# A change to a kernel

A Trainium2 kernel in raw Bass. Each change is traced through the code before it is run; then its result is given, and at the end why.

## The inputs

The reference program's inputs, by name, type and shape:

~~~text
L0_attn_x: float32 [2, 2048, 128]
L0_attn_W_in: float32 [642, 128]
L0_attn_conv_w: float32 [384, 1, 4]
L0_attn_conv_b: float32 [384]
L0_attn_A_log: float32 [2]
L0_attn_dt_bias: float32 [2]
L0_attn_D_skip: float32 [2]
L0_attn_W_out: float32 [128, 256]
L0_ffn_w_gate: float32 [128, 8]
L0_ffn_w_noise: float32 [128, 8]
L0_ffn_Wd: float32 [8, 128, 64]
L0_ffn_bd: float32 [8, 64]
L0_ffn_Wu: float32 [8, 64, 128]
L0_ffn_bu: float32 [8, 128]
L1_attn_W_q: float32 [128, 128]
L1_ffn_router_w: float32 [8, 128]
L1_ffn_w1: float32 [8, 512, 128]
L1_ffn_b1: float32 [8, 512]
L1_ffn_w2: float32 [8, 128, 512]
L1_ffn_b2: float32 [8, 128]
~~~

## The kernel

This version passes the check below. Parts that the changes do not touch are left out, as marked.

~~~python
from contextlib import ExitStack
import concourse.bass as bass
from concourse import mybir
F32 = mybir.dt.float32
F32R = mybir.dt.float32r
I32 = mybir.dt.int32
U32 = mybir.dt.uint32
ALU = mybir.AluOpType
ACT = mybir.ActivationFunctionType
AX = mybir.AxisListType
P = 128
TILE = 512
CH = TILE // P
NT = 8
NB = 2
NCHUNK = NT * CH
H = 2
N = 64
TAPS = 4
HIST = TAPS - 1
NE = 8
M0 = 4
FT = 4
EPS = 1e-5
SERIES = 9
T = NT // NB * TILE
TC = T // P
BLK = 512
NCAP = T // BLK
NBK = 2 * T // BLK + NE - 1
BIAS = FT + 1
ROW = P + 2
NROW = NE * NCAP + NBK - NE
C_ID, C_TRI, C_ONE, C_REV = 0, P, 2 * P, 3 * P
C_CAP = C_REV + NE
C_STEP = C_CAP + NE
C_J = C_STEP + NCAP
C_E = C_J + NBK
C_TOK = C_E + NE
C_COLS = C_TOK + TC
class Steps:
    def __init__(self, sem, per):
        self.sem, self.per = sem, per
    def begin(self, t, k=0):
        self.base, self.k = t * self.per, k
    def inc(self, ins):
        ins.then_inc(self.sem, 1)
        self.k += 1
    def wait(self, eng, back=0):
        eng.wait_ge(self.sem, self.base + self.k - back)
    def then(self, eng, op, *args, **named):
        if self.k:
            self.wait(eng)
        self.inc(op(*args, **named))
    def end(self):
        assert self.k == self.per, (self.sem, self.k, self.per)
def weave(*parts):
    parts = list(parts)
    while parts:
        for p in list(parts):
            if next(p, parts) is parts:
                parts.remove(p)
def advance(part, n):
    for _ in range(n):
        next(part, None)
SPLIT, FRONT, SSD, MOE, TAIL = range(5)
PE_ROUND = (
# ... lines 68 to 76 left out
ACT_ROUND = (
# ... lines 78 to 86 left out
DVE_ROUND = (
# ... lines 88 to 96 left out
POOL_ROUND = (
# ... lines 98 to 106 left out
URGENT = ((MOE, 11), (SSD, 0), (SSD, 1), (SSD, 2), (SSD, 3), (SSD, 4), (SSD, 5), (SSD, 6), (TAIL, 1))
QA = 0
QS = QA + 13
def rounds(do, after_first):
    for i in range(NT + 3):
        do(i, i % 2)
        if i == 0:
            after_first()
def in_round(table, i, b, stages):
    for group in table:
        calls = []
        for stage, k, behind in group:
            t = i - behind
            if not 0 <= t < NT:
                continue
            if stages[stage] is not None:
                calls.append((stages[stage], t, (b + behind) % 2, k))
        yield calls
def build_kernel(nc, x, xT, W_inT, conv_w, conv_b, A_log, dt_bias, D_skip, W_outT, w_gate, WdT, bd,
                 Wu, bu, Wq, router_wT, w1T, w2T, bias, const, sel, pad, out, wd, xs_d, ys_d):
    ctx = ExitStack()
    with ctx:
        def sb(name, shape, dt=F32):
            return ctx.enter_context(nc.sbuf_tensor(name, shape, dt))
        def bank(name):
            return ctx.enter_context(nc.psum_tensor(name, [P, 512], F32))
        def sem(name):
            return ctx.enter_context(nc.semaphore(name))
# ... lines 135 to 167 left out
        K_DT, K_DA, K_CS, K_REST, K_TOT = range(5)
# ... lines 169 to 175 left out
        BC = [sb(f"BC{b}", [P, TILE]) for b in range(NB)]
# ... lines 177 to 181 left out
        E = sb("E", [P, H, CH, P])
# ... lines 183 to 185 left out
        M = E
# ... lines 187 to 199 left out
        G = [sb(f"G{b}", [P, P]) for b in range(NB)]
# ... lines 201 to 212 left out
        KR = [sb(f"KR{b}", [P, P + NE]) for b in range(NB)]
# ... lines 214 to 219 left out
        LEAD = TC // 2
# ... lines 221 to 230 left out
        bmul = sb("bmul", [P, NBK, BIAS, NE])
        bsel = [sb(f"bsel{b}", [P, NBK, BIAS]) for b in range(NB)]
        sched = [sb(f"sched{b}", [P, 2, NBK], I32) for b in range(NB)]
        xg = [sb(f"xg{b}", [P, CH, ROW]) for b in range(2)]
        stage = [sb(f"stage{b}", [P, 4, TILE], F32R) for b in range(2)]
        RH, RU, RY, RD, LAG = 4, 3, 6, 8, 2
        did, didf = [sb(f"did{b}", [P, CH], U32) for b in range(RD)], sb("didf", [P, CH])
        xe_hi, xe_lo = [wst[:, b, :] for b in range(2)], [wst[:, 2 + b, :] for b in range(2)]
        h1 = [acc[:, 0, :], acc[:, 1, :], raw[:, 0, 0:TILE], raw[:, 1, 0:TILE]]
        h1_hi = [x_hi[0][:], x_hi[1][:], Win_hi[:, 0:TILE], sb("h1_hi3", [P, TILE], F32R)[:]]
        h1_lo = [x_lo[0][:], x_lo[1][:], Win_lo[:, 0:TILE], sb("h1_lo3", [P, TILE], F32R)[:]]
        yT = [dAU[:, b, :, :].rearrange("p c q -> p (c q)") for b in range(2)]
        ysb = [E[:, b, :, :] for b in range(2)] + [v[:, h, :].rearrange("p (c q) -> p c q", c=CH)
                                                 for v in z2 for h in range(H)]
        yl = [v.rearrange("p k (c q) -> p k c q", c=CH) for v in
              (xs[0][:, :, :], xs[1][:, :, :], h0[:, 0:2, :], h0[:, 2:4, :])]
        o_sb = [xdt[:, b, :, :] for b in range(2)] + [v[:] for v in x1]
        ps = [bank(f"ps{i}") for i in range(8)]
        ps4 = [p[:, :].rearrange("p (c q) -> p c q", c=CH) for p in ps]
        up_bank, down_bank = (0, 1, 3), (2, 6)
        LATE = NT - 2
        s_first = sem("s_first")
        s_in0 = sem("s_in0")
        s_prep0 = sem("s_prep0")
        s_in = sem("s_in")
        s_wraw, s_x = sem("s_wraw"), sem("s_x")
        s_prep = sem("s_prep")
        s_wd0, s_wd = sem("s_wd0"), sem("s_wd")
        s_whi, s_w = sem("s_whi"), sem("s_w")
        s_p0 = {e: sem(f"s_p0_{e}") for e in ("pe", "act", "dve")}
        s_absv = sem("s_absv")
        s_p0chain = sem("s_p0chain")
        s_xhi, s_xlo = sem("s_xhi"), sem("s_xlo")
        s_cur, s_dAU = sem("s_cur"), sem("s_dAU")
        s_proj = sem("s_proj")
        s_hist, s_raw, s_zt = sem("s_hist"), sem("s_raw"), sem("s_zt")
        s_tap = Steps(sem("s_tap"), 9)
        s_th = sem("s_th")
        s_conv = sem("s_conv")
        s_z = sem("s_z")
        s_C0 = sem("s_C0")
        s_scan = sem("s_scan")
        s_ssd = sem("s_ssd")
        S_TX0, S_ROW0, S_TX1, S_ROW1, S_TB, S_SC, S_INC0, S_INC1, S_Y0, S_Y1 = range(1, 11)
        s_cs = sem("s_cs")
        s_exp, s_mask, s_Cs = sem("s_exp"), sem("s_mask"), sem("s_Cs")
        s_xdt, s_Bw, s_M = sem("s_xdt"), sem("s_Bw"), sem("s_M")
        s_state = Steps(sem("s_state"), 1 + CH * H)
        s_yd, s_yg = sem("s_yd"), sem("s_yg")
        s_ln = {k: (Steps(sem(f"s_{k}"), (2 * CH if k == "ln4" else 1) + CH + (CH - 1)),
                    sem(f"s_{k}v"), sem(f"s_{k}r")) for k in ("ln1", "ln2", "ln4")}
        s_norm = {k: sem(f"s_{k}n") for k in ("ln1", "ln2", "ln4")}
        s_moe = sem("s_moe")
        E_XT, E_LG, E_H0, E_H1, E_H2, E_H3, E_GT, E_B0, E_B1, E_B2, E_B3 = range(1, 12)
        s_moeO = sem("s_moeO")
        s_moeA = sem("s_moeA")
        A_XT, A_H0, A_H1, A_H2, A_H3, A_GT = range(1, 7)
        s_moeD = sem("s_moeD")
        D_LG, D_B0, D_B1, D_B2, D_B3 = range(1, 6)
        s_tail = sem("s_tail")
        s_x2T, s_G = sem("s_x2T"), sem("s_G")
        s_x1hi, s_x1lo = sem("s_x1hi"), sem("s_x1lo")
        s_ra, s_raexp = Steps(sem("s_ra"), 19), sem("s_rae")
        s_pad, s_wst = sem("s_pad"), sem("s_wst")
        s_rwc = sem("s_rwc")
        s_KIp, s_Gr, s_KI = sem("s_KIp"), sem("s_Gr"), sem("s_KI")
        s_pre, s_pev = sem("s_pre"), sem("s_pev")
        s_ln3, s_ln3v, s_ln3r, s_ln3n = Steps(sem("s_ln3"), 3), sem("s_ln3v"), sem("s_ln3r"), sem("s_ln3n")
        s_lg = sem("s_lg")
        s_rb, s_rbexp = Steps(sem("s_rb"), 48), sem("s_rbe")
        s_rank = sem("s_rank")
        s_scat = sem("s_scat")
        s_xg = [sem(f"s_xg{b}") for b in range(2)]
        s_stage = [sem(f"s_stage{b}") for b in range(2)]
        s_did0, s_did = sem("s_did0"), sem("s_did")
        s_xt, s_xehi, s_xelo = sem("s_xt"), sem("s_xehi"), sem("s_xelo")
        s_up, s_relu, s_hhi, s_hlo, s_down = (sem(n) for n in
                                              ("s_up", "s_relu", "s_hhi", "s_hlo", "s_down"))
        s_yT, s_yt, s_ysb = sem("s_yT"), sem("s_yt"), sem("s_ysb")
        s_ysc = [sem(f"s_ysc{b}") for b in range(RY)]
        s_yl = [sem(f"s_yl{b}") for b in range(4)]
        s_out = [sem(f"s_out{b}") for b in range(4)]
        block = ctx.enter_context(nc.Block())
        R_EXP2, R_GZ, R_SUM, R_POS, R_SCHED = 12, 13, 23, 29, 45
        def mm3(pe, dst, a_hi, a_lo, b_hi, b_lo, start=True, stop=True):
            pe.matmul(dst, a_hi, b_hi, start=start, stop=False)
            pe.matmul(dst, a_hi, b_lo, start=False, stop=False)
            return pe.matmul(dst, a_lo, b_hi, start=False, stop=stop)
        @block.sync
        def _(sp_):
            sp_.dma_start(Win_sb, W_inT).then_inc(s_first, 16)
            sp_.dma_start(xT_sb[:, 0:1, :], xT[:, 0:1, :]).then_inc(s_first, 16)
            sp_.dma_start(convw_sb[:], conv_w).then_inc(s_first, 16)
            sp_.dma_start(convb_sb[:], conv_b).then_inc(s_first, 16)
            sp_.dma_start(xT_sb[:, 1:4, :], xT[:, 1:4, :]).then_inc(s_in0, 16)
            sp_.dma_start(const_sb[:], const).then_inc(s_in0, 16)
            sp_.dma_start(small_sb[:, 0, :], A_log).then_inc(s_in0, 16)
            sp_.dma_start(small_sb[:, 1, :], dt_bias).then_inc(s_in0, 16)
            sp_.dma_start(small_sb[:, 2, :], D_skip).then_inc(s_in0, 16)
            sp_.dma_start(xT_sb[:, 4:8, :], xT[:, 4:8, :]).then_inc(s_in0, 16)
            for dst, src in ((Wout_sb, W_outT), (wgate_sb, w_gate), (bd_sb, bd), (Wu_sb, Wu),
                             (bu_sb, bu), (Wq_sb, Wq), (rw_sb, router_wT), (btab, bias)):
                sp_.dma_start(dst[:], src).then_inc(s_in, 16)
            sp_.dma_start(Wd_sb, WdT).then_inc(s_in, 16)
            sp_.dma_start(sel_sb, sel).then_inc(s_in, 16)
            def keep(t):
                sp_.wait_ge(s_w, 2 * (t + 1))
                sp_.dma_start(wd[t, :, :], wst[:, :, :].rearrange("p k q -> p (k q)").bitcast(F32)).then_inc(s_wst, 16)
            def tile(t, b):
                if t >= 1:
                    keep(t - 1)
                sp_.dma_start(wraw[:, 0, :], w1T[:, t * TILE:(t + 1) * TILE]).then_inc(s_wraw, 16)
                sp_.dma_start(wraw[:, 1, :], w2T[:, t * TILE:(t + 1) * TILE]).then_inc(s_wraw, 16)
                sp_.wait_ge(s_conv, 3 * t + 1)
                if t >= 1:
                    sp_.wait_ge(s_ssd, 10 * (t - 1) + S_SC)
                    sp_.wait_ge(s_Cs, 2 * t)
                sp_.dma_start(C0[b][:], BC[b][N:2 * N, :]).then_inc(s_C0, 16)
                if t >= 1:
                    sp_.wait_ge(s_ln["ln1"][0].sem, s_ln["ln1"][0].per * (t - 1) + 1)
                sp_.dma_start(x_sb[:], x[:, CH * t:CH * (t + 1), :]).then_inc(s_x, 16)
            for t in range(NT):
                tile(t, t % NB)
                lo, hi = t % 4 * NROW // 4 * BLK, (t % 4 + 1) * NROW // 4 * BLK
                sp_.dma_start(xs_d[t // 4][lo:hi, :], pad[lo:hi, :]).then_inc(s_pad, 16)
            keep(NT - 1)
            sp_.wait_ge(s_wst, 16 * NT)
            def load_x(n):
                b, j = divmod(n, NBK)
                if j == 0:
                    sp_.wait_ge(s_rb.sem, s_rb.per * b + R_SCHED)
                    sp_.wait_ge(s_scat, 16 * 2 * TC * (b + 1))
                row = sp_.value_load(sched[b][0:1, 0, j:j + 1], min_val=0, max_val=NROW - 1)
                if n >= 2:
                    sp_.wait_ge(s_xt, n - 1)
                    sp_.wait_ge(s_did, n - 1)
                sp_.dma_start(xg[n % 2][:], xs_d[b].rearrange("(n p c) r -> n p c r", p=P, c=CH)[bass.ds(row, 1), :, :, :]
                              .rearrange("o p c r -> (o p) c r")).then_inc(s_xg[n % 2], 16)
            def load_w(n):
                b, j = divmod(n, NBK)
                e = sp_.value_load(sched[b][0:1, 1, j:j + 1], min_val=0, max_val=NE - 1)
                if n >= 2:
                    sp_.wait_ge(s_down, FT * (n - 1))
                sp_.dma_start(stage[n % 2][:, :, :].rearrange("p k q -> p (k q)").bitcast(F32),
                              wd[bass.ds(e, 1), :, :].rearrange("o p q -> (o p) q")).then_inc(s_stage[n % 2], 16)
            def back(u):
                b, i = divmod(u, NT // NB)
                sp_.wait_ge(s_yg, 2 * NT)
                for k in range(RY):
                    sp_.wait_ge(s_ysc[k], 16 * CH * (((b + 1) * NBK + RY - 1 - k) // RY))
                if u >= 4:
                    sp_.wait_ge(s_ln["ln4"][0].sem, s_ln["ln4"][0].per * (u - 4) + 2 * CH)
                sp_.dma_start(yl[u % 4], ys_d[b][0:2 * T, :].rearrange("(s p c) q -> p s c q", s=2, p=P)
                              [:, :, CH * i:CH * (i + 1), :]).then_inc(s_yl[u % 4], 16)
            def store(u):
                sp_.wait_ge(s_norm["ln4"], u + 1)
                sp_.dma_start(out[:, CH * u:CH * (u + 1), :], o_sb[u % 4]).then_inc(s_out[u % 4], 16)
# ... lines 388 to 410 left out
        LN_RES = 1
# ... lines 412 to 430 left out
        def ln_pool(pool, k, t):
            bn, mv, rstd = stats[k]
            L, r, per = nc.gpsimd, s_ln[k][2], 4
            pool.wait_ge(s_ln[k][1], t + 1)
            if t >= 1:
                pool.wait_ge(s_norm[k], t)
            L.tensor_scalar(rstd[:], mv[:, :, 1], EPS, None, ALU.add).then_inc(r, 1)
            L.tensor_scalar(shift[k][:], mv[:, :, 0], -1.0, None, ALU.mult).then_inc(r, 1)
            pool.wait_ge(r, per * t + 1)
            L.tensor_tensor(rstd[:], rstd[:], half[:], ALU.pow).then_inc(r, 1)
            pool.wait_ge(r, per * t + 3)
            L.tensor_tensor(shift[k][:], shift[k][:], rstd[:], ALU.mult).then_inc(r, 1)
        def ln_act(act, k, t, x):
            act.wait_ge(s_ln[k][2], 4 * (t + 1))
            for c in range(CH):
                ins = nc.scalar.activation(x[:, c, :], x[:, c, :], ACT.Identity,
                                           scale=stats[k][2][:, c:c + 1], bias=shift[k][:, c:c + 1])
            ins.then_inc(s_norm[k], 1)
        def over_e(v, n=CH):
            return v[:, :].unsqueeze(2).to_broadcast([P, n, NE])
        def over_c(v, n=CH):
            return v.unsqueeze(1).to_broadcast([P, n, NE])
        def router_dve(dve, t, logits, emptied):
            st = s_ra
            lg, m1, m2, key, kmax, oh1, oh2, d, e2, g, tot = route
            V = nc.vector
            st.begin(t)
            V.tensor_copy(lg[:], logits).then_inc(emptied, 1)
            dve.wait_ge(emptied, 5 * t + D_LG)
            st.then(dve, V.tensor_reduce, m1[:], lg[:], AX.X, ALU.max)
            yield
            def first_of(src, m, oh):
                st.then(dve, V.tensor_tensor, key[:], src[:], over_e(m), ALU.is_equal)
                yield
                st.then(dve, V.tensor_tensor, key[:], key[:], over_c(rev), ALU.mult)
                yield
                st.then(dve, V.tensor_reduce, kmax[:], key[:], AX.X, ALU.max)
                yield
                st.then(dve, V.tensor_tensor, oh[:], key[:], over_e(kmax), ALU.is_equal)
                yield
# ... lines 471 to 473 left out
            yield
            st.then(dve, V.tensor_reduce, m2[:], g[:], AX.X, ALU.max)
            yield
            yield from first_of(g, m2, oh2)
# ... lines 478 to 496 left out
        def router_act(act, t):
            act.wait_ge(s_ra.sem, s_ra.per * t + 12)
            nc.scalar.activation(route[8][:], route[7][:], ACT.Exp).then_inc(s_raexp, 1)
        def sorter_dve(dve, b, psr):
            st, V = s_rb, nc.vector
            st.begin(b)
            dve.wait_ge(s_lg, TC // 2 * (b + 1))
            st.inc(V.tensor_reduce(m1[:], lg[:], AX.X, ALU.max))
            yield
            kmax = x3[b][:, :, P]
            def first_of(src, m, at, oh):
                st.then(dve, V.tensor_tensor, key[:], src[:], over_e(m, TC), ALU.is_equal)
                yield
                st.then(dve, V.tensor_tensor, key[:], key[:], over_c(rev, TC), ALU.mult)
                yield
                st.then(dve, V.tensor_reduce, at, key[:], AX.X, ALU.max)
                yield
                st.then(dve, V.tensor_tensor, oh[:], key[:], at.unsqueeze(2).to_broadcast([P, TC, NE]),
                        ALU.is_equal)
                yield
# ... lines 517 to 519 left out
            yield
            st.then(dve, V.tensor_reduce, m2[:], gz[:], AX.X, ALU.max)
            yield
            yield from first_of(gz, m2, km[:, :], oh2)
# ... lines 524 to 539 left out
            def shifted(v, n):
                return v[:, LEAD - n:LEAD + TC - n, :]
# ... lines 542 to 595 left out
            yield
            st.then(dve, V.tensor_reduce, bsel[b][:], bmul[:], AX.X, ALU.add)
            yield
            st.end()
        def sorter_act(act, b):
            act.wait_ge(s_rb.sem, s_rb.per * b + R_EXP2)
            nc.scalar.activation(e2[:], dd[:], ACT.Exp).then_inc(s_rbexp, 1)
            act.wait_ge(s_rb.sem, s_rb.per * b + R_GZ)
            nc.scalar.activation(gz[:], gz[:], ACT.Exp).then_inc(s_rbexp, 1)
        @block.tensor
        def _(pe):
# ... lines 607 to 752 left out
            def tail(t, b, k):
                if k == 1:
# ... lines 755 to 766 left out
                    if t >= LATE:
# ... lines 768 to 770 left out
                        mm.then_inc(s_tail, 1)
            def attention(b, bank, part):
                if part == 0:
                    pe.wait_ge(s_G, NT // NB * (b + 1))
                    pe.wait_ge(s_x2T, NT // NB * (b + 1))
                    if b == 0:
                        pe.wait_ge(s_z, 2 * NT)
                    else:
                        pe.wait_ge(s_moeD, 5 * NT)
                    pe.wait_ge(s_prep, 1)
                    pe.matmul(bank[:, 0:P], Wq_sb[:], G[b][:], start=True, stop=True)
                    pe.matmul(bank[:, P:P + NE], G[b][:], rwc[:], start=True, stop=True).then_inc(s_KIp, 1)
                else:
                    pe.wait_ge(s_Gr, b + 1)
                    pe.matmul(bank[:, P + NE:P + 2 * NE], Wq_sb[:], Gr[:], start=True, stop=True
                              ).then_inc(s_KIp, 1)
            def half(g, bank, lag):
                b, i = divmod(g, TC // 2)
                if i < lag:
                    pe.wait_ge(s_KI, b + 1)
                else:
                    pe.wait_ge(s_pev, g + 1 - lag)
                for k in range(2):
                    c = 2 * i + k
                    u = NT // NB * b + c // CH
                    mm = pe.matmul(bank[:, k * (P + NE):(k + 1) * (P + NE)],
                                   x2T[:, u, (c % CH) * P:(c % CH + 1) * P], KR[b][:], start=True, stop=True)
                mm.then_inc(s_pre, 1)
            def ranks(b, bank):
                pe.wait_ge(s_rb.sem, s_rb.per * b + R_SUM)
                pe.wait_ge(s_pev, TC // 2 * (b + 1))
                rows = bank[:, 0:TC * NE]
                pe.matmul(rows, tri, sumA[:, LEAD:, :].rearrange("p c e -> p (c e)"), start=True, stop=False)
                pe.matmul(rows, ones, sumC[:, LEAD - 1:LEAD + TC - 1, :].rearrange("p c e -> p (c e)"),
                          start=False, stop=True)
                pe.matmul(bank[:, TC * NE:(TC + 1) * NE], ones, sumC[:, LEAD + TC - 1, :], start=True, stop=True
                          ).then_inc(s_rank, 1)
            def turn_x(n):
                pe.wait_ge(s_xg[n % 2], 16 * (n // 2 + 1))
                if n == 0:
                    pe.wait_ge(s_x2T, LATE)
                    pe.wait_ge(s_ln["ln1"][0].sem, s_ln["ln1"][0].per * NT)
                else:
                    pe.wait_ge(s_xehi, n)
                    pe.wait_ge(s_xelo, n)
                for c in range(CH):
                    mm = pe.transpose(ps4[4][:, c, :], xg[n % 2][:, c, 0:P], ident)
                mm.then_inc(s_xt, 1)
            def turn_y(n):
                pe.wait_ge(s_yT, n + 1)
                if n == 0:
                    pe.wait_ge(s_x2T, NT)
                else:
                    pe.wait_ge(s_ysb, n)
                for c in range(CH):
                    mm = pe.transpose(ps4[5][:, c, :], yT[n % 2][:, c * P:(c + 1) * P], ident)
                mm.then_inc(s_yt, 1)
            def up(q):
                n, f = divmod(q, FT)
                if f == 0:
                    pe.wait_ge(s_xehi, n + 1)
                    pe.wait_ge(s_xelo, n + 1)
                    pe.wait_ge(s_stage[n % 2], 16 * (n // 2 + 1))
                if q == 0:
                    pe.wait_ge(s_rb.sem, s_rb.per)
                    pe.wait_ge(s_Bw, 2 * NT)
                if q >= RU:
                    pe.wait_ge(s_hhi, q + 1 - RU)
                r, st = slice(f * P, (f + 1) * P), stage[n % 2]
                mm3(pe, ps[up_bank[q % RU]][:, :], st[:, 0, r], st[:, 1, r], xe_hi[n % 2], xe_lo[n % 2]
                    ).then_inc(s_up, 1)
            def down(q):
                n, f = divmod(q, FT)
                pe.wait_ge(s_hhi, q + 1)
                if f == 0:
                    if n == 0:
                        pe.wait_ge(s_G, LATE)
                        pe.wait_ge(s_state.sem, s_state.per * NT)
                    elif n == 1:
                        pe.wait_ge(s_moeD, 5 * NT)
                    else:
                        pe.wait_ge(s_yT, n - 1)
                r, st, i, dst = slice(f * P, (f + 1) * P), stage[n % 2], q % RH, ps[down_bank[n % 2]][:, :]
                pe.matmul(dst, st[:, 2, r], h1_hi[i], start=f == 0, stop=False)
                pe.matmul(dst, st[:, 3, r], h1_hi[i], start=False, stop=False)
                pe.wait_ge(s_hlo, q + 1)
                pe.matmul(dst, st[:, 2, r], h1_lo[i], start=False, stop=f == FT - 1).then_inc(s_down, 1)
            def experts(b):
                first, last = NBK * FT * b, NBK * FT * (b + 1)
                turn_x(NBK * b)
                turn_x(NBK * b + 1)
                up(first)
                up(first + 1)
                for q in range(first, last):
                    n, f = divmod(q, FT)
                    if q + LAG < last:
                        up(q + LAG)
                    if f == 1 and n + 2 < NBK * (b + 1):
                        turn_x(n + 2)
                    if q == QA:
                        attention(1, ps[7], 0)
                    if q == QA + 1:
                        attention(1, ps[7], 1)
                    if QA + 2 <= q < QA + 2 + TC // 2:
                        half(TC // 2 + q - QA - 2, ps[7], 1)
                    down(q)
                    if f == 2 and n > NBK * b:
                        turn_y(n - 1)
                    if q == QS + 3:
                        ranks(1, ps[7])
                turn_y(NBK * (b + 1) - 1)
            def ahead(i, g):
                if (i, g) in ((NT - 1, 6), (NT - 1, 7)):
                    attention(0, ps[0], g - 6)
                if i == NT and g < 4:
                    for k in (0, 1):
                        half(2 * g + k, ps[k], 2)
                if (i, g) == (NT, 7):
                    ranks(0, ps[0])
            def round_(i, b):
                for g, calls in enumerate(in_round(PE_ROUND, i, b, (None, front, ssd, moe, tail))):
                    for f, *a in calls:
                        f(*a)
                    ahead(i, g)
            def time_steps():
                pe.wait_ge(s_in0, 16 * 6)
                for n in range(NCHUNK):
                    mm = pe.matmul(ps[7][:, n * H:(n + 1) * H], xT_sb[:, n // CH, (n % CH) * P:(n % CH + 1) * P],
                                   Win_sb[:, 640:642], start=True, stop=True)
                mm.then_inc(s_p0["pe"], 1)
                pe.wait_ge(s_in, 16 * 10)
                pe.matmul(ps[4][:, 0:NE], ones, rw_sb[:], start=True, stop=True).then_inc(s_rwc, 1)
                pe.wait_ge(s_p0["dve"], 1)
                flat = dA[:, :, :].rearrange("p n h -> p (n h)")
                pe.matmul(ps[6][:, 0:H * NCHUNK], tri, flat, start=True, stop=True)
                pe.matmul(ps[5][:, 0:H * NCHUNK], ones, flat, start=True, stop=True).then_inc(s_p0["pe"], 1)
# ... lines 907 to 913 left out
        def _(act):
            S = nc.scalar
            def split(t, b, k):
                if t == 1 and k == 0:
                    return
                if t >= 2:
                    act.wait_ge(s_proj, 5 * (t - 1))
                S.activation(x_hi[b][:], xT_sb[:, t, :],
                             ACT.Copy).then_inc(s_xhi, 1)
                if t >= 1:
                    act.wait_ge(s_tap.sem, s_tap.per * t)
                    act.wait_ge(s_hist, 2 * t)
                S.activation(raw[:, :, 0:HIST], hist0[:] if t % (NT // NB) == 0 else hist[1 - b][:, :, :], ACT.Copy
                             ).then_inc(s_hist, 1)
            def front(t, b, k):
                if k < 3:
# ... lines 930 to 932 left out
                    S.activation(acc[:, k, :], ps[(b + k) % 2][:, :], ACT.Identity,
                                 scale=convw_sb[:, k, HIST:TAPS], bias=convb_sb[:, k:k + 1])
                    S.activation(raw[:, k, HIST:], ps[(b + k) % 2][:, :], ACT.Copy).then_inc(s_raw, 1)
                elif k < 5:
# ... lines 937 to 961 left out
            def ssd(t, b, k):
                if k < H:
# ... lines 964 to 968 left out
                    for c in range(CH):
                        ins = S.activation(E[:, k, c, :], ps4[(2, 5)[k]][:, c, :], ACT.Relu, scale=-1.0,
                                           bias=cur[b][:, c, k, K_CS:K_CS + 1])
                    ins.then_inc(s_cs, 1)
                    S.activation(Cs[:, k, :], ps[(2, 5)[k]][0:N, :], ACT.Exp)
                    act.wait_ge(s_cs, 2 * t + k + 1)
                    S.activation(E[:, k, :, :], E[:, k, :, :], ACT.Exp, scale=-1.0).then_inc(s_exp, 1)
            A, B = ps[6], ps[7]
            def moe(t, b, k):
                if k == 0:
                    ln_act(act, "ln1", t, x1[b])
                elif k == 1:
                    act.wait_ge(s_moe, 11 * t + E_XT)
                    if t >= 1:
                        act.wait_ge(s_moe, 11 * (t - 1) + E_H3)
                        act.wait_ge(s_x1lo, t)
                    S.activation(x1T[:], A[:, :], ACT.Copy).then_inc(s_moeA, 1)
                    S.activation(x1T_hi[:], A[:, :], ACT.Copy).then_inc(s_x1hi, 1)
                elif k in (3, 4):
                    for m in (0, 1) if k == 3 else (2, 3):
                        act.wait_ge(s_moe, 11 * t + E_H0 + m)
                        if m == 0 and t >= 1:
                            act.wait_ge(s_moeO, t)
                        S.activation(h0[:, m, :], (A if m % 2 == 0 else B)[:, :], ACT.Relu,
                                     bias=bd_sb[:, m:m + 1]).then_inc(s_moeA, 1)
                elif k == 5:
                    router_act(act, t)
                elif k == 6:
                    act.wait_ge(s_moe, 11 * t + E_GT)
                    S.activation(gT[:], A[0:2 * NE, :], ACT.Copy).then_inc(s_moeA, 1)
            def tail(t, b, k):
                if k == 0:
                    ln_act(act, "ln2", t, x2)
                else:
                    act.wait_ge(s_tail, 2 * t + (1 if t < LATE else 2))
                    S.activation(x2T[:, t, :], ps[4 if t < LATE else 5][:, :], ACT.Copy).then_inc(s_x2T, 1)
            def keep(g, bank):
                act.wait_ge(s_pre, g + 1)
                if g >= 4:
                    act.wait_ge(s_lg, g - 3)
                    act.wait_ge(s_ln3n, g - 3)
                S.activation(xp[:, g % 4, :, :], bank[:, 0:2 * (P + NE)].rearrange("p (k q) -> p k q", k=2),
                             ACT.Copy).then_inc(s_pev, 1)
            def norm(g):
                b, i = divmod(g, TC // 2)
                act.wait_ge(s_ln3r, 4 * (g + 1))
                act.wait_ge(s_pev, g + 1)
                for k in range(2):
                    at = slice(2 * g + k, 2 * g + k + 1)
                    ins = S.activation(x3[b][:, 2 * i + k, 0:P], xp[:, g % 4, k, 0:P], ACT.Identity,
                                       scale=rstd3[:, at], bias=shift3[:, at])
                ins.then_inc(s_ln3n, 1)
            def split_x(n):
                act.wait_ge(s_xt, n + 1)
                if n == 0:
                    act.wait_ge(s_wst, 16 * NT)
                if n >= 2:
                    act.wait_ge(s_up, FT * (n - 1))
                S.activation(xe_hi[n % 2], ps[4][:, :], ACT.Copy).then_inc(s_xehi, 1)
            def out_y(n):
                b, j = divmod(n, NBK)
                act.wait_ge(s_down, FT * (n + 1))
                if n >= 2:
                    act.wait_ge(s_yt, n - 1)
                S.activation(yT[n % 2], ps[down_bank[n % 2]][:, :], ACT.Identity, bias=bsel[b][:, j, FT:FT + 1]
                             ).then_inc(s_yT, 1)
            def experts(b):
                first, last = NBK * FT * b, NBK * FT * (b + 1)
                split_x(NBK * b)
                split_x(NBK * b + 1)
                for q in range(first, last):
                    n, f = divmod(q, FT)
                    j = n - NBK * b
                    bank = ps[up_bank[q % RU]]
                    if q == first:
                        act.wait_ge(s_rb.sem, s_rb.per * (b + 1))
                        act.wait_ge(s_conv, 3 * NT)
                    act.wait_ge(s_up, q + 1)
                    if q >= RH:
                        act.wait_ge(s_hlo, q + 1 - RH)
                    S.activation(h1[q % RH], bank[:, :], ACT.Relu, bias=bsel[b][:, j, f:f + 1]
                                 ).then_inc(s_relu, 1)
                    if q >= RH:
                        act.wait_ge(s_down, q + 1 - RH)
                    S.activation(h1_hi[q % RH], bank[:, :], ACT.Relu, bias=bsel[b][:, j, f:f + 1]
                                 ).then_inc(s_hhi, 1)
                    if f == 0 and j >= 1:
                        out_y(n - 1)
                    if f == 2 and j + 2 < NBK:
                        split_x(n + 2)
                    if QA + 2 <= q < QA + 2 + TC // 2:
                        keep(TC // 2 + q - QA - 2, ps[7])
                    if q == QS + 1:
                        sorter_act(act, 1)
                    u, at = divmod(n - NBK - 8, 2)
                    if 0 <= u < NT // NB and at == 0 and f == 2:
                        ln_act(act, "ln4", u, o_sb[u % 4])
                out_y(NBK * (b + 1) - 1)
            def ahead(i, g):
                if i == NT and g < 4:
                    for k in (0, 1):
                        keep(2 * g + k, ps[k])
                if i == NT and 1 <= g < 5:
                    for k in (0, 1):
                        norm(2 * (g - 1) + k)
                if (i, g) == (NT, 6):
                    sorter_act(act, 0)
            def round_(i, b):
                for g, calls in enumerate(in_round(ACT_ROUND, i, b, (split, front, ssd, moe, tail))):
                    for f, *a in calls:
                        f(*a)
                    ahead(i, g)
            def time_steps():
                split(1, 1, None)
                act.wait_ge(s_in0, 16 * 6)
                S.activation(expA[:], small_sb[:, 0, :], ACT.Exp).then_inc(s_p0["act"], 1)
                act.wait_ge(s_absv, 1)
                S.activation(sp[1][:], sp[1][:], ACT.Exp, scale=-1.0).then_inc(s_p0["act"], 1)
                act.wait_ge(s_p0["pe"], 2)
                ps6v = ps[6][:, 0:H * NCHUNK].rearrange("p (n h) -> p n h", h=H)
                ps5v = ps[5][:, 0:H * NCHUNK].rearrange("p (n h) -> p n h", h=H)
                S.activation(cols[:, :, :, K_CS], ps6v, ACT.Copy).then_inc(s_p0["act"], 1)
                S.activation(cols[:, :, :, K_TOT], ps5v, ACT.Copy).then_inc(s_p0["act"], 1)
                act.wait_ge(s_p0["dve"], 2)
                S.activation(cols[:, :, :, K_REST], cols[:, :, :, K_REST], ACT.Exp).then_inc(s_p0["act"], 1)
                S.activation(cols[:, :, :, K_TOT], cols[:, :, :, K_TOT], ACT.Exp).then_inc(s_p0["act"], 1)
                act.wait_ge(s_in, 16 * 10)
                act.wait_ge(s_prep, 1)
            act.wait_ge(s_prep0, 1)
            rounds(round_, time_steps)
            for b in range(NB):
                experts(b)
            for u in range(NT // NB, NT):
                ln_act(act, "ln4", u, o_sb[u % 4])
        @block.vector
        def _(dve):
            V = nc.vector
            p0 = Steps(s_p0chain, 0)
            p0.begin(0)
            def do(ins):
                p0.inc(ins)
                p0.wait(dve)
            for b in range(NB):
                V.memset(carry[b][:], 0.0)
                V.memset(G[b][:], 0.0)
            V.memset(hist0[:], 0.0)
            for part in (sumA, sumB, sumC):
                V.memset(part[:], 0.0)
            for part in (cumA, cumB):
# ... lines 1118 to 1253 left out
            def tail(t, b, k):
                if k == 1:
                    dve.wait_ge(s_tail, 2 * t + (2 if t < LATE else 1))
                    V.tensor_tensor(G[t // (NT // NB)][:], G[t // (NT // NB)][:], ps[2 if t < LATE else 5][:, 0:P],
                                    ALU.add).then_inc(s_G, 1)
                    yield
            def attention(b, bank):
                dve.wait_ge(s_KIp, 2 * b + 1)
                V.tensor_tensor(KR[b][:, 0:P], bank[:, 0:P], ident, ALU.add)
                V.tensor_copy(Gr[:], bank[:, P:P + NE]).then_inc(s_Gr, 1)
                yield
            def attention2(b, bank):
                dve.wait_ge(s_KIp, 2 * b + 2)
                V.tensor_tensor(KR[b][:, P:P + NE], bank[:, P + NE:P + 2 * NE], rwc[:], ALU.add
                                ).then_inc(s_KI, 1)
                yield
# ... lines 1270 to 1284 left out
            def logits3(g):
                i = g % (TC // 2)
                dve.wait_ge(s_ln3r, 4 * (g + 1))
                dve.wait_ge(s_pev, g + 1)
                V.tensor_tensor(lg[:, 2 * i:2 * i + 2, :], xp[:, g % 4, :, P:P + NE],
                                rstd3[:, 2 * g:2 * g + 2].unsqueeze(2).to_broadcast([P, 2, NE]), ALU.mult
                                ).then_inc(s_lg, 1)
                yield
            def dest(n):
                b, j = divmod(n, NBK)
                dve.wait_ge(s_xg[n % 2], 16 * (n // 2 + 1))
                dve.wait_ge(s_rb.sem, s_rb.per * (b + 1))
                if n >= 1:
                    dve.wait_ge(s_did, n)
                if n >= RD:
                    dve.wait_ge(s_ysc[(n - RD) % RY], 16 * CH * ((n - RD) // RY + 1))
                V.tensor_scalar(didf[:], xg[n % 2][:, :, P], kb[b][:, j:j + 1], float(T), ALU.not_equal, ALU.mult
                                ).then_inc(s_did0, 1)
                dve.wait_ge(s_did0, n + 1)
                V.tensor_tensor(did[n % RD][:], didf[:], xg[n % 2][:, :, P + 1], ALU.add).then_inc(s_did, 1)
                yield
            def low_x(n):
                dve.wait_ge(s_xehi, n + 1)
                dve.wait_ge(s_xt, n + 1)
                V.tensor_tensor(xe_lo[n % 2], ps[4][:, :], xe_hi[n % 2].bitcast(F32), ALU.subtract
                                ).then_inc(s_xelo, 1)
            def take_y(n):
                dve.wait_ge(s_yt, n + 1)
                if n >= RY:
                    dve.wait_ge(s_ysc[n % RY], 16 * CH * (n // RY))
                if n == 0:
                    dve.wait_ge(s_scan, NT)
                V.tensor_copy(ysb[n % RY], ps4[5]).then_inc(s_ysb, 1)
            def norm3(g):
                b, i = divmod(g, TC // 2)
                dve.wait_ge(s_ln3r, 4 * (g + 1))
                for k in range(2):
                    at = slice(2 * g + k, 2 * g + k + 1)
                    ins = V.tensor_scalar(x3[b][:, 2 * i + k, 0:P], xp[:, g % 4, k, 0:P], rstd3[:, at], shift3[:, at],
                                          ALU.mult, ALU.add)
                ins.then_inc(s_ln3n, 1)
                yield
            def finish(u):
                b, i = divmod(u, NT // NB)
                st, y, o = s_ln["ln4"][0], yl[u % 4], o_sb[u % 4]
                st.begin(u)
                dve.wait_ge(s_yl[u % 4], 16 * (u // 4 + 1))
                if u >= 4:
                    dve.wait_ge(s_out[u % 4], 16 * (u // 4))
                for k in range(2):
                    for c in range(CH):
                        at = CH * i + c
                        if k == 1:
                            st.wait(dve, back=CH - 1)
                        st.inc(V.scalar_tensor_tensor(out=o[:, c, :], in0=y[:, k, c, :],
                                                      scalar=gate[b][:, k, at:at + 1],
                                                      in1=x3[b][:, at, 0:P] if k == 0 else o[:, c, :],
                                                      op0=ALU.mult, op1=ALU.add))
                        yield
                yield from ln_stats(dve, "ln4", u, o)
            def experts(b):
                sort = sorter_dve(dve, 1, ps[7])
                done = None
                for n in (NBK * b, NBK * b + 1):
                    low_x(n)
                    weave(dest(n))
                for q in range(NBK * FT * b, NBK * FT * (b + 1)):
                    n, f = divmod(q, FT)
                    i = q % RH
                    dve.wait_ge(s_hhi, q + 1)
                    V.tensor_tensor(h1_lo[i], h1[i], h1_hi[i].bitcast(F32), ALU.subtract
                                    ).then_inc(s_hlo, 1)
                    if f == 2 and n + 2 < NBK * (b + 1):
                        low_x(n + 2)
                        weave(dest(n + 2))
                    if f == 3 and n > NBK * b:
                        take_y(n - 1)
                    if q == QA:
                        weave(attention(1, ps[7]))
                    if q == QA + 1:
                        weave(attention2(1, ps[7]))
                    if QA + 3 <= q < QA + 3 + TC // 2:
                        weave(stats3(TC // 2 + q - QA - 3))
                    if QA + 5 <= q < QA + 5 + TC // 2:
                        weave(logits3(TC // 2 + q - QA - 5))
                        weave(norm3(TC // 2 + q - QA - 5))
                    advance(sort, {0: 7, 1: 6, 2: 4, 3: 6, 5: 6, 6: 7, 7: 7, 8: 6}.get(q - QS, 0))
                    u, at = divmod(n - NBK - 7, 2)
                    if 0 <= u < NT // NB and at == 0:
                        if f == 0:
                            done = finish(u)
                        advance(done, (0, 6, 6, 5)[f])
                take_y(NBK * (b + 1) - 1)
            sort0 = sorter_dve(dve, 0, ps[0])
            def ahead(i, g):
                if (i, g) == (NT - 1, 7):
                    yield from attention(0, ps[0])
                if (i, g) == (NT, 0):
                    yield from attention2(0, ps[0])
                if i == NT and 1 <= g < 5:
                    for k in (0, 1):
                        yield from stats3(2 * (g - 1) + k)
                if i == NT and 2 <= g < 6:
                    for k in (0, 1):
                        yield from logits3(2 * (g - 2) + k)
                for _ in range({(NT, 6): 13, (NT, 7): 10, (NT + 1, 0): 12, (NT + 1, 1): 13, (NT + 1, 2): 2}.get((i, g), 0)):
                    next(sort0, None)
                    yield
            def round_(i, b):
                for g, calls in enumerate(in_round(DVE_ROUND, i, b, (None, front, ssd, moe, tail))):
                    urgent = [({front: FRONT, ssd: SSD, moe: MOE, tail: TAIL}[f], a[-1]) in URGENT
                              for f, *a in calls]
                    weave(*(f(*a) for (f, *a), u in zip(calls, urgent) if u))
                    weave(*(f(*a) for (f, *a), u in zip(calls, urgent) if not u), ahead(i, g))
            def time_steps():
                dve.wait_ge(s_in, 16 * 10)
                do(V.tensor_scalar(Wout_sb[:], Wout_sb[:], 0.5, None, ALU.mult))
                V.tensor_copy(sel_r[:], sel_sb)
                do(V.tensor_copy(bu_r[:, 0, :], bu_sb[:]))
                do(V.tensor_tensor(bu_r[:, 1, :], bu_sb[:], bu_r[:, 0, :].bitcast(F32), ALU.subtract))
                V.memset(half[:], -0.5).then_inc(s_prep, 1)
                v_, u_, s_, s2, q_ = sp
                dve.wait_ge(s_in0, 16 * 6)
                dve.wait_ge(s_p0["pe"], 1)
                raw_dt = ps[7][:, 0:H * NCHUNK].rearrange("p (n h) -> p n h", h=H)
                do(V.tensor_tensor(v_[:], raw_dt, small_sb[:, 1:2, :].to_broadcast([P, NCHUNK, H]), ALU.add))
                do(V.tensor_scalar(s2[:], v_[:], -1.0, None, ALU.mult))
                V.tensor_tensor(u_[:], s2[:], v_[:], ALU.max).then_inc(s_absv, 1)
                dve.wait_ge(s_p0["act"], 2)
                do(V.tensor_scalar(s2[:], u_[:], 2.0, None, ALU.add))
                do(V.reciprocal(s_[:], s2[:]))
                do(V.tensor_tensor(s_[:], s_[:], u_[:], ALU.mult))
                do(V.tensor_tensor(s2[:], s_[:], s_[:], ALU.mult))
                do(V.tensor_scalar(q_[:], s2[:], 1.0 / (2 * SERIES - 1), None, ALU.mult))
                for k in range(SERIES - 2, 0, -1):
                    do(V.scalar_tensor_tensor(out=q_[:], in0=q_[:], scalar=1.0 / (2 * k + 1), in1=s2[:],
                                              op0=ALU.add, op1=ALU.mult))
                do(V.tensor_scalar(q_[:], q_[:], 1.0, 2.0, ALU.add, ALU.mult))
                do(V.tensor_tensor(q_[:], q_[:], s_[:], ALU.mult))
                do(V.scalar_tensor_tensor(out=dtv[:], in0=v_[:], scalar=0.0, in1=q_[:], op0=ALU.max,
                                          op1=ALU.add))
                do(V.scalar_tensor_tensor(out=dA[:], in0=dtv[:], scalar=-1.0,
# ... lines 1427 to 1445 left out
        def _(pool):
            L = nc.gpsimd
            def split(t, b, k):
                if t == 1 and k == 0:
                    return
                xt = xT_sb[:, t, :]
                pool.wait_ge(s_xhi, t + 1)
                L.tensor_tensor(x_lo[b][:], xt, x_hi[b][:].bitcast(F32), ALU.subtract).then_inc(s_xlo, 1)
# ... lines 1454 to 1468 left out
            def parts(src, hi, lo, hisem, losem, n):
                L.tensor_copy(hi, src).then_inc(hisem, 1)
                pool.wait_ge(hisem, n)
                L.tensor_tensor(lo, src, hi.bitcast(F32), ALU.subtract).then_inc(losem, 1)
            def front(t, b, k):
                if k == 4:
                    if t > 0:
                        decays(t, b)
                elif k >= 5:
                    pool.wait_ge(s_whi, 2 * t + k - 4)
                    L.tensor_tensor(wst[:, 2 * (k - 5) + 1, :], wraw[:, k - 5, :],
                                    wst[:, 2 * (k - 5), :].bitcast(F32), ALU.subtract).then_inc(s_w, 1)
# ... lines 1481 to 1497 left out
            def moe(t, b, k):
                if k == 1:
                    pool.wait_ge(s_x1hi, t + 1)
                    if t >= 1:
                        pool.wait_ge(s_moe, 11 * (t - 1) + E_H3)
                    L.tensor_tensor(x1T_lo[:], x1T[:], x1T_hi[:].bitcast(F32), ALU.subtract
                                    ).then_inc(s_x1lo, 1)
                elif k == 11:
                    ln_pool(pool, "ln2", t)
            def between():
                split(1, 1, None)
                pool.wait_ge(s_in, 16 * 10)
                parts(Wd_sb, Wd_hi[:], Wd_lo[:], s_wd0, s_wd, 1)
                decays(0, 0)
            def norm3(g):
                at = slice(2 * g, 2 * g + 2)
                pool.wait_ge(s_ln3v, g + 1)
                L.tensor_scalar(rstd3[:, at], mv3[:, at, 1], EPS, None, ALU.add).then_inc(s_ln3r, 1)
                L.tensor_scalar(shift3[:, at], mv3[:, at, 0], -1.0, None, ALU.mult).then_inc(s_ln3r, 1)
                pool.wait_ge(s_ln3r, 4 * g + 1)
                L.tensor_tensor(rstd3[:, at], rstd3[:, at], half[:, 0:2], ALU.pow).then_inc(s_ln3r, 1)
                pool.wait_ge(s_ln3r, 4 * g + 3)
                L.tensor_tensor(shift3[:, at], shift3[:, at], rstd3[:, at], ALU.mult).then_inc(s_ln3r, 1)
            def scatter(b, lo, hi):
                if lo == 0:
                    pool.wait_ge(s_pad, 16 * 4 * (b + 1))
                    pool.wait_ge(s_ln3n, TC // 2 * (b + 1))
                    pool.wait_ge(s_rb.sem, s_rb.per * b + R_POS)
                for i in range(lo, hi):
                    c, k = divmod(i, 2)
                    L.indirect_dma_start(xs_d[b][:, :], bass.IndirectOffsetOnAxis(ap=pos[b][:, k, c:c + 1], axis=0),
                                         x3[b][:, c, :], None).then_inc(s_scat, 16)
            def put_y(n):
                b = n // NBK
                pool.wait_ge(s_ysb, n + 1)
                pool.wait_ge(s_did, n + 1)
                for c in range(CH):
                    L.indirect_dma_start(ys_d[b][:, :], bass.IndirectOffsetOnAxis(ap=did[n % RD][:, c:c + 1], axis=0),
                                         ysb[n % RY][:, c, :], None).then_inc(s_ysc[n % RY], 16)
            def experts():
                for n in range(NB * NBK):
                    for g in range(TC // 2):
                        if (QA + 4 + g) // FT == n:
                            norm3(TC // 2 + g)
                    if n >= 1:
# ... lines 1543 to 1551 left out
            def ahead(i, g):
                if i == NT and 1 <= g < 5:
                    for k in (0, 1):
                        norm3(2 * (g - 1) + k)
                at = {(NT, 7): (0, 5), (NT + 1, 1): (5, 11), (NT + 1, 3): (11, 15), (NT + 1, 6): (15, 32)}.get((i, g))
                if at:
                    scatter(0, *at)
            def round_(i, b):
                for g, calls in enumerate(in_round(POOL_ROUND, i, b, (split, front, ssd, moe, None))):
                    for f, *a in calls:
                        f(*a)
                    ahead(i, g)
            rounds(round_, between)
            experts()
def layouts(i):
    import numpy as np
    f = {k: np.asarray(v) for k, v in i.items()}
    def rows(v, n=P):
        return np.ascontiguousarray(np.broadcast_to(v[None, :], (n,) + v.shape))
# ... lines 1571 to 1587 left out
    pad[:, P + 1] = T + np.arange(NROW * BLK)
    bias = np.concatenate([f["L1_ffn_b1"].reshape(NE, FT, P), f["L1_ffn_b2"].reshape(NE, 1, P)], 1)
    sel = np.concatenate([np.repeat(np.eye(NE, dtype=np.float32), 64, 1), np.eye(NE, dtype=np.float32)], 1)
    sel = np.concatenate([sel, sel], 0)
    d = {
# ... lines 1593 to 1607 left out
        "router_wT": f["L1_ffn_router_w"].T,
        "w1T": f["L1_ffn_w1"].transpose(2, 0, 1).reshape(P, NE * FT * P),
        "w2T": f["L1_ffn_w2"].reshape(NE, P, FT, P).transpose(3, 0, 2, 1).reshape(P, NE * FT * P),
        "bias": bias.transpose(2, 1, 0),
        "pad": pad,
        "const": const,
# ... lines 1614 to 1616 left out
def kernel(**inputs):
# ... lines 1618 to 1623 left out
    for name, a in data.items():
        arrays[f"in_{name}"] = a
        args[name] = nc.dram_tensor(f"in_{name}", a.shape, mybir.dt.from_np(a.dtype), kind="ExternalInput").ap()
    args["out"] = nc.dram_tensor("out_x", (P, NCHUNK, P), F32, kind="ExternalOutput").ap()
    args["wd"] = nc.dram_tensor("w_split", (NE, P, 4 * TILE), F32).ap()
    args["xs_d"] = [nc.dram_tensor(f"x_sorted{b}", (NROW * BLK, ROW), F32).ap() for b in range(NB)]
    args["ys_d"] = [nc.dram_tensor(f"y_back{b}", (2 * T + NROW * BLK, P), F32).ap() for b in range(NB)]
# ... lines 1631 to 1635 left out
~~~

## The check

Each version is built for the chip and then run in the instruction-level simulator with its race detector on. The run must end, and the outputs must be finite and agree with the reference within bounds. A version can fail by a data race, a semaphore race, a deadlock, NaN or inf, wrong values, a read of memory that it has not written, or a refusal by the build. The simulator fills memory that was never written with NaN and refuses most reads of bytes that still belong to an earlier tile.

## Change 1, to the kernel above

~~~diff
--- before.py
+++ after.py
@@ -836,6 +836,8 @@
                     pe.wait_ge(s_Bw, 2 * NT)
                 if q >= RU:
                     pe.wait_ge(s_hhi, q + 1 - RU)
+                    if (q - RU) % FT == 1:
+                        pe.wait_ge(s_hlo, q + 1 - RU)
                 r, st = slice(f * P, (f + 1) * P), stage[n % 2]
                 mm3(pe, ps[up_bank[q % RU]][:, :], st[:, 0, r], st[:, 1, r], xe_hi[n % 2], xe_lo[n % 2]
                     ).then_inc(s_up, 1)
@@ -1044,10 +1046,11 @@
                         act.wait_ge(s_rb.sem, s_rb.per * (b + 1))
                         act.wait_ge(s_conv, 3 * NT)
                     act.wait_ge(s_up, q + 1)
-                    if q >= RH:
-                        act.wait_ge(s_hlo, q + 1 - RH)
-                    S.activation(h1[q % RH], bank[:, :], ACT.Relu, bias=bsel[b][:, j, f:f + 1]
-                                 ).then_inc(s_relu, 1)
+                    if f != 1:
+                        if q >= RH:
+                            act.wait_ge(s_hlo, q + 1 - RH)
+                        S.activation(h1[q % RH], bank[:, :], ACT.Relu, bias=bsel[b][:, j, f:f + 1]
+                                     ).then_inc(s_relu, 1)
                     if q >= RH:
                         act.wait_ge(s_down, q + 1 - RH)
                     S.activation(h1_hi[q % RH], bank[:, :], ACT.Relu, bias=bsel[b][:, j, f:f + 1]
@@ -1351,6 +1354,11 @@
                 for q in range(NBK * FT * b, NBK * FT * (b + 1)):
                     n, f = divmod(q, FT)
                     i = q % RH
+                    if f == 1:
+                        dve.wait_ge(s_up, q + 1)
+                        V.tensor_scalar(h1[i], ps[up_bank[q % RU]][:, :], bsel[b][:, n - NBK * b, f:f + 1], 0.0,
+                                        ALU.add, ALU.max).then_inc(s_relu, 1)
+                        dve.wait_ge(s_relu, q + 1)
                     dve.wait_ge(s_hhi, q + 1)
                     V.tensor_tensor(h1_lo[i], h1[i], h1_hi[i].bitcast(F32), ALU.subtract
                                     ).then_inc(s_hlo, 1)
~~~

### Trace

1. The diff, hunk by hunk.
 - Hunk 1, PE `up(q)`: for `q >= RU` with `(q - RU) % FT == 1`, adds a wait on `s_hlo` at `q + 1 - RU`. It guards the reuse of a bank in `up_bank = (0, 1, 3)`.
 - Hunk 2, ACT `experts`: for `f == 1` drops the `h1[q % RH]` activation, its `s_relu` increment and the `s_hlo` wait at `q + 1 - RH`. The `s_down` wait and the `h1_hi` write stay.
 - Hunk 3, DVE `experts`: for `f == 1` adds a `s_up` wait, a `tensor_scalar` from `ps[up_bank[q % RU]]` into `h1[i]` that increments `s_relu`, and a wait `s_relu >= q + 1`. It reads column `f` of `bsel[b][:, n - NBK * b]`.

2. Sizes: T = 8/2·512 = 2048, so NBK = 4096/512 + 7 = 15. Each `experts(b)` runs 60 trips: b=0 has q 0..59, b=1 has q 60..119. `f == 1` gives q = 1, 5, 9, ..., 117. Since RH = FT = 4, `h1[i]` is then always `h1[1] = acc[:, 1, :]`. The bank rotates: q=1 uses ps[1], q=5 uses up_bank[2] = ps[3], q=9 uses ps[0].

3. Operands of the new instruction: output fp32 SBUF, one tensor input in PSUM, one [P,1] fp32 pointer scalar and the immediate 0.0. It computes max(x + bias, 0), the same as Relu with bias. VectorE may read one PSUM tensor input. Shapes are [P, 512] on both sides. Legal, with the right value.

4. Is `bsel[b]` ready for DVE? The last `s_rb` step writes it, and `dest(n)` ran `dve.wait_ge(s_rb.sem, s_rb.per * (b + 1))` before the q loop. Is `acc[:, 1, :]` free at q=1? At q=0 ACT waited `s_conv, 3 * NT`, and DVE took `s_hhi >= 1` from an ACT instruction behind that wait. Both of these inputs to the change are ordered.

5. Does the new PE wait hang? PE trip q calls `up(q + 2)`, whose new wait is `s_hlo >= q`. The preceding `down(q-1)` already held `pe.wait_ge(s_hlo, q)`. Example: `up(4)` in trip 2 asks `s_hlo >= 2`, and `down(1)` in trip 1 asked for that. Middle: `up(8)` in trip 6 asks 6, as `down(5)` did. Across the boundary, `up(60)` has (57 % 4) = 1 and asks 58, while `down(57)` asked 58. So no new cycle comes from PE.

6. Does the DVE side hang? At q=1 DVE needs `s_up >= 2`, given by `up(first + 1)` before the PE loop. Its trip 0 contains `attention(1)`, which needs `s_KIp` = 3; PE issues that matmul in trip 0 after `up(2)` and before `down(0)`, whose `s_hlo >= 1` DVE posted before the attention. For b=1, q=61 needs `s_up >= 62`, from `up(61)`. All progress.

7. Was the removed ACT wait needed for `h1_hi[1]`? At q=5 ACT keeps `s_down >= 2`. `down(1)` completes only after `s_hlo >= 2`, so DVE's subtraction of q=1, which read `h1_hi[1]` and `h1[1]`, has finished. The remaining wait covers it. The new DVE write to `h1[1]` at q=5 follows DVE's own read at q=1, and by DVE's `s_hhi >= 5` in trip 4 ACT had passed `s_down >= 1` only. But DVE's own `s_up >= 6` before that write covers the earlier read: PE issues `up(5)` after `down(2)`, which waited `s_hlo >= 3`.

8. Bank release: `up(4)` overwrites ps[1] after both ACT's `s_hhi >= 2` and DVE's `s_hlo >= 2`. The subtraction that posts `s_hlo` is a later DVE instruction than the bank read, so its increment covers that read; its own read of `h1[1]` relies on the `s_relu` wait, if that wait means what it should. That depends on the count.

9. Who increments `s_relu`? Now ACT for q = 0, 2, 3, 4, 6, ... and DVE for q = 1, 5, .... DVE's wait at q=1 is `dve.wait_ge(s_relu, 2)`, meant as "ACT's q=0 plus DVE's q=1". Can ACT's q=2 be counted instead? ACT after q=0: trip 1 waits `s_up >= 2`, skips the h1 block, writes `h1_hi[1]`. It does not wait on DVE. Trip 2: `act.wait_ge(s_up, 3)`, q < RH so no `s_hlo` wait, then writes `h1[2]` with `.then_inc(s_relu, 1)`. `up(2)` has q < RU and needs no release, and PE issues it in trip 0.

10. So the value 2 is reachable as {ACT q=0, ACT q=2} while DVE's `tensor_scalar` is still in flight. Even ACT q=3 can add one, because `up(3)` needs only `s_hhi >= 1`. DVE is late as well: before q=1 it does `h1_lo[0]` and the attention step, whose matmul PE issued after `up(2)`. Nothing orders ACT's q=2 increment against DVE's wait, so different increments can meet it.

11. Does this persist? At q=5 the wait is for 6. Before it ACT contributes q=0, 2, 3, 4 and DVE q=1, a total of 5. ACT's q=6 waits `s_up >= 7` and `s_hlo >= 3`; `s_hlo >= 3` was posted by DVE in trip 2, and `up(6)` needs `s_hhi >= 4`. Neither depends on DVE's q=5, so ACT's q=6 can supply the sixth. The last one, q=117, has ACT's q=118 beside it in the same way.

12. Consequence: DVE may pass the wait and run the subtraction reading `h1[1]` right after its own write. The Trainium skill's VectorE page says the DRAIN does not make a same-engine read-after-write safe and measures stale tails. So the wait is needed, and it is not sound.

13. A further place: `tensor_scalar` and ACT's `h1_hi` activation for q=1 both read ps[1], both gated only by `s_up >= 2`. The Trainium skill's PSUM page says that two engines reading one bank and quadrant at once raise a collision, reads against reads included. Nothing orders the two, but whether they overlap depends on timing: at q=1 ACT's read comes early, while DVE is still in trip 0. It is a possible fault, behind the semaphore one.

14. Weighing: capacity, legality, deadlock and stale bank reuse close. The shared count on `s_relu` is unordered on every schedule, from the first `f == 1` trip, and the detector should meet it at DVE's wait for 2. The same-bank read and the dependent read of `h1[1]` could give a data race instead, ranked second. The forecast is a semaphore race on `s_relu`.

Verdict before the run: it fails with a semaphore race (chance of passing: 5 in 100).

### Result

The version failed with a data race.

~~~text
PsumBankConflict: PSUM bank conflict (core 0): DVE READ(ps1) and the earlier Activation READ(ps1) both use PSUM bank 1, partitions 0-31, and nothing orders them: the earlier instruction is Activation instruction #397 and engine DVE is only synchronized with Activation instructions through #396.
Prior Instruction I-5173 : ACT Activation wait:S[s_up]>=2 out=[dt.float32r@x_hi1_set:[[512, 128], [1, 512]]] in=[dt.float32@ps1_set:[[512, 128], [1, 512]], dt.float32@bsel0_set+1:[[75, 128], [1, 1]], 1, 0] func=ActivationFunctionType.Relu  update:S[s_hhi]++1
Current Instruction I-7506 : DVE TensorScalarPtr wait:S[s_up]>=2 out=[dt.float32@acc_set+512:[[1536, 128], [1, 512]]] in=[dt.float32@ps1_set:[[512, 128], [1, 512]], dt.float32@bsel0_set+1:[[75, 128], [1, 1]], 0] op0=AluOpType.add reverse0=False op1=AluOpType.max reverse1=False apply_transpose=False is_tensor_scalar_addr=False is_scalar_tensor_tensor=False is_tensor_tensor_scan=False negate_second_output=False  update:S[s_relu]++1
~~~

## Trying a fix

Step 13 found it: at `q = 1`, ACT's `h1_hi` read (I-5173) and DVE's `tensor_scalar` (I-7506) use ps1, both behind `s_up >= 2`. Waiting for `s_hhi` orders them at every `f == 1`. For steps 9-11, count only DVE on `s_relu`.

~~~diff
--- before.py
+++ after.py
@@ -1050,6 +1050,5 @@
                         if q >= RH:
                             act.wait_ge(s_hlo, q + 1 - RH)
-                        S.activation(h1[q % RH], bank[:, :], ACT.Relu, bias=bsel[b][:, j, f:f + 1]
-                                     ).then_inc(s_relu, 1)
+                        S.activation(h1[q % RH], bank[:, :], ACT.Relu, bias=bsel[b][:, j, f:f + 1])
                     if q >= RH:
                         act.wait_ge(s_down, q + 1 - RH)
@@ -1357,7 +1356,8 @@
                     if f == 1:
                         dve.wait_ge(s_up, q + 1)
+                        dve.wait_ge(s_hhi, q + 1)
                         V.tensor_scalar(h1[i], ps[up_bank[q % RU]][:, :], bsel[b][:, n - NBK * b, f:f + 1], 0.0,
                                         ALU.add, ALU.max).then_inc(s_relu, 1)
-                        dve.wait_ge(s_relu, q + 1)
+                        dve.wait_ge(s_relu, n + 1)
                     dve.wait_ge(s_hhi, q + 1)
                     V.tensor_tensor(h1_lo[i], h1[i], h1_hi[i].bitcast(F32), ALU.subtract
~~~

`s_hhi >= q + 1` puts DVE's bank read after ACT's, and PE's `s_hlo` wait still protects that bank. With ACT's increments gone, `s_relu >= n + 1` counts one DVE write per block, 30 in all. ACT's remaining `h1` writes precede the `h1_hi` write that posts `s_hhi`. DVE already took that wait in the same trip, so no cycle is added. A left-out waiter on `s_relu` would hang; none is printed. Chance of passing: 90 in 100.

The patched version passed the check.

The run confirms that the three edits together pass; none was tested alone, and the patched version was not run on a chip. It cures the fault: DVE's bank read follows ACT's, and DVE's write keeps its own count. DVE still computes the `f == 1` Relu, but the two reads can no longer overlap. The forecast's left-out waiter is a guess; none showed.

## Why change 1 failed

The deciding rule is in the Trainium skill's PSUM page: accesses by two engines to one bank and quadrant must be ordered, reads included. A common wait on the producer gives no order between its readers. Before the change ACT made both reads on its own queue, and DVE's subtraction touched only SBUF copies.

A chip can be harmed. That page reports `PSUM_COLLISION`, status 1004 and mostly wrong data for overlapping ScalarE and VectorE reads. Whether these reads overlap in time was not run; q = 1 may miss, while later trips such as q = 5 have the same unordered pair.

The trace in hindsight. Step 14 went wrong. Step 13 had found the pair but called it "a possible fault, behind the semaphore one", because overlap "depends on timing". The check asks only whether the reads are ordered. Program order also showed the ranking: DVE's `tensor_scalar` stands before `dve.wait_ge(s_relu, q + 1)`, so the bank access is met first.

The `s_relu` race of steps 9 to 11 holds by the code for ACT's q = 2 and q = 6, though no run reported it. The patched version lacks it: only DVE increments `s_relu`, awaited at `n + 1`.

Step 10's "Even ACT q=3 can add one" is false. ACT's trip 2 ends in `keep(8)`, which needs `s_pre` at 9, hence `half(8)`, hence `s_KI` at 2 from DVE's `attention2` in trip 1, after the disputed wait. Its reason was incomplete as well: `up(3)` is issued behind `down(0)`, which waits for `s_hlo` at 1.

To carry over. When a change moves one of two accesses to a PSUM bank and quadrant to another engine, check that completion semaphores order the two accesses with each other, not only each with the producer. Where the other engine's access comes earlier, rank an unordered pair against another fault on the same engine by where the instruction stands in program order, not by how likely the overlap looks.
